# A change to a kernel

A Trainium2 kernel in Tile. Each change is traced through the code before it is run; then its result is given, and at the end why.

## The inputs

From the reference program:

~~~python
kernel_name = 'mk_decoder_preln_d1_seqx_r4_af1ab0'
~~~

The reference program's inputs, by name, type and shape:

~~~text
x: float32 [2, 512, 1024]
ctx_4096: float32 [2, 1024, 1024]
L0_attn_w_qkv: float32 [1536, 1024]
L0_attn_b_qkv: float32 [1536]
L0_attn_w_o: float32 [1024, 1024]
L0_attn_b_o: float32 [1024]
L0_xattn_x1_scale: float32 [1]
L0_xattn_x1_zp: float32 [1]
L0_xattn_x2_scale: float32 [1]
L0_xattn_x2_zp: float32 [1]
L0_ffn_W_org: float32 [1024, 1024]
L0_ffn_lora_down: float32 [8, 1024, 64]
L0_ffn_lora_up: float32 [8, 64, 1024]
L0_ffn_lora_keys: float32 [8, 128]
L0_ffn_Wq: float32 [128, 1024]
~~~

## The kernel

This version passes the check below.

~~~python
import math
from contextlib import ExitStack
import concourse.bass as bass
import concourse.tile as tile
from concourse import mybir
from concourse.masks import make_identity
from concourse._compat import with_exitstack
F32 = mybir.dt.float32
BF16 = mybir.dt.bfloat16
AF = mybir.ActivationFunctionType
ALU = mybir.AluOpType
AX = mybir.AxisListType
P = 128
B, S, D = 2, 512, 1024
NH, NKV, HD = 32, 8, 32
CTX = 1024
E, R = 8, 64
KD = 128
NT = S // P
NK = D // P
NC = NH * HD // P
KV = NKV * HD
EPS = 1e-5
QMIN, QMAX = 0.0, 255.0
ROUND = 1.5 * 2.0**23
MASKED = -1e20
BIG = 3.0e38
HALF = 128.0
IN_ORDER = {
    getattr(mybir.EngineType, n) for n in ('PE', 'DVE', 'Activation', 'Pool')
}
NS = 3
QUERIES = ((3,), (2,), (1, 0))
KEYS = ((0,), (1,), (2, 3))
SLOT_S = (3.4, 2.9, 3.8)
SLOT_T = (0.8, 1.6, 0.8)
SIDE = (3.4, 3.8, 3.2)
FILL_1 = 113.0
FILL_2 = 80.0
@with_exitstack
def kernel_body(
    ctx: ExitStack,
    tc: tile.TileContext,
    x: bass.AP,
    cx: bass.AP,
    wqT: bass.AP,
    wkvT: bass.AP,
    bqk: bass.AP,
    bv: bass.AP,
    woT: bass.AP,
    bo: bass.AP,
    qp: bass.AP,
    worgT: bass.AP,
    down: bass.AP,
    up: bass.AP,
    keysT: bass.AP,
    wqfT: bass.AP,
    cos: bass.AP,
    sin: bass.AP,
    out: bass.AP,
):
    nc = tc.nc
    ctx.enter_context(tc.manual_schedule(engines=IN_ORDER))
    stack = ctx.enter_context(ExitStack())
    pool = lambda name, bufs, on=stack, **kw: on.enter_context(tc.tile_pool(name=name, bufs=bufs, **kw))
    PSUM = bass.MemoryType.PSUM
    const = pool("const", 1)
    ring = pool("ring", 1)
    act = pool("act", 2)
    xres = pool("xres", 1)
    xnp = pool("xn", 2)
    small = pool("small", 2)
    ps_mm = pool("ps_mm", 3, space=PSUM)
    attn = ExitStack()
    kvp = pool("kv", 2, attn)
    qtp = pool("qt", 8, attn)
    rope = pool("rope", 1, attn)
    ptp = pool("pt", 1, attn)
    msp = pool("ms", 3, attn)
    rows = pool("rows", 2, attn)
    ps_sc = pool("ps_sc", 1, attn, space=PSUM)
    ps_pv = pool("ps_pv", 1, attn, space=PSUM)
    def constant(shape, name, dtype=F32):
        return const.tile(shape, dtype, tag=name, name=name)
    def load_x(dst, i):
        nc.sync.dma_start(dst, x[i * P : (i + 1) * P, :])
    xt = [xres.tile([P, D], F32, tag=f"x{t}", name=f"x0_{t}") for t in range(NT)]
    load_x(xt[0], 0)
    ident = constant([P, P], "ident")
    make_identity(nc, ident)
    identb = constant([P, P], "identb", BF16)
    nc.vector.tensor_copy(identb, ident)
    ones = constant([P, P], "ones")
    nc.gpsimd.memset(ones, 1.0)
    onesb = constant([P, P], "onesb", BF16)
    nc.gpsimd.memset(onesb, 1.0)
    power = constant([P, 1], "power")
    nc.gpsimd.memset(power, -0.5)
    mask = constant([P, S], "mask", BF16)
    nc.gpsimd.memset(mask, 0.0)
    nc.gpsimd.affine_select(
        out=mask[:, S - P :],
        in_=mask[:, S - P :],
        compare_op=ALU.is_ge,
        fill=MASKED,
        base=0,
        pattern=[[-1, P]],
        channel_multiplier=1,
    )
    spread = constant([P, P], "spread", BF16)
    nc.gpsimd.memset(spread, 1.0)
    for sign, base in ((1, -3), (-1, 5)):
        nc.gpsimd.affine_select(
            out=spread,
            in_=spread,
            compare_op=ALU.is_ge,
            fill=0.0,
            base=base,
            pattern=[[-32 * sign, 4], [0, 32]],
            channel_multiplier=sign,
        )
    terms = []
    for i in range(2):
        m = constant([P, NT, 4, 32], f"terms{i}", BF16)
        nc.gpsimd.memset(m, 0.0)
        terms.append(m)
    def load_tiles(src, name, cols, per, width, where):
        rows = src.shape[0]
        tiles = []
        for j in range(rows // P // per):
            w = where([P, per, width], f"{name}{j}")
            nc.sync.dma_start(
                w, src[j * per * P : (j + 1) * per * P, cols].rearrange("(c p) n -> p c n", p=P)
            )
            tiles.append(w)
        return lambda k: tiles[k // per][:, k % per, :]
    def load_rows(src, name, where):
        n = src.shape[1]
        return load_tiles(src, name, slice(0, n), 1024 // n, n, where)
    def ring_a(shape, name, dtype=F32):
        return ring.tile(shape, dtype, tag="a", bufs=4, name=name)
    def ring_b(shape, name, dtype=F32):
        return ring.tile(shape, dtype, tag="b", bufs=8, name=name)
    mm_pools = [ps_mm] * 3
    mm_count = [0]
    def mm(shape, name, dtype=F32):
        mm_count[0] += 1
        return mm_pools[mm_count[0] % len(mm_pools)].tile(shape, dtype, tag="mm", name=name)
    turn = [0]
    xn_done = []
    def evacuate(dst, src):
        turn[0] += 1
        if turn[0] % 2 or not xn_done or free[0]:
            nc.scalar.copy(dst, src)
        else:
            nc.vector.tensor_copy(dst, src)
    def moments(src, name):
        st = small.tile([P, 2, 6], F32, tag="bnst", name=f"st_{name}")
        for h in range(2):
            nc.vector.bn_stats(st[:, h, :], src[:, h * 512 : (h + 1) * 512])
        mv = small.tile([P, 2], F32, tag="mv", name=f"mv_{name}")
        nc.vector.bn_aggr(mv, st.rearrange("p a b -> p (a b)"))
        rstd = small.tile([P, 1], F32, tag="rstd", name=f"rstd_{name}")
        nc.vector.tensor_scalar(rstd, mv[:, 1:2], EPS, None, ALU.add)
        nc.gpsimd.tensor_tensor(rstd, rstd, power, ALU.pow)
        return mv[:, 0:1], rstd
    def normal(dst, src, mean, rstd):
        nc.vector.tensor_scalar(dst, src, mean, rstd, ALU.subtract, ALU.mult)
    def transpose_f32(dst, t, src, name):
        for g in range(NK // 4):
            ps = mm([P, 4, P], f"tr_{name}_{g}")
            for j in range(4):
                k = 4 * g + j
                nc.tensor.transpose(ps[:, j, :], src[:, k * P : (k + 1) * P], ident)
                yield 0.11
            evacuate(dst[g][:, :, t * P : (t + 1) * P], ps)
    now = [0.0]
    done = {}
    def finish(key):
        done[key] = now[0]
    def ready(key, us):
        return key in done and now[0] >= done[key] + us
    queue = []
    credit = [0.0]
    at = [0.0]
    def step():
        key, gen = queue[0]
        try:
            us = next(gen)
            if us is None:
                return False
            credit[0] -= us
            now[0] += us
        except StopIteration:
            queue.pop(0)
            if key[0] != "q" and key[0] != "k":
                finish(key)
        return True
    def may_start():
        key = queue[0][0]
        if key == "post":
            return at[0] >= NC + 1.5
        return key[0] != "q" or key[1] <= at[0] + NC - 2.25
    def fill(us):
        credit[0] += us
        while queue and credit[0] > 0 and may_start():
            if not step():
                credit[0] = min(credit[0], 3.0)
                break
    def need(key):
        while key not in done:
            if any(k == key for k, _ in queue):
                step()
            else:
                side_piece()
    soon, side = [], []
    spare = [0.0]
    free = [False]
    def piece(us, fn, key=None, where=side, apart=False):
        where.append((us, fn, key, apart))
        if free[0]:
            side_piece()
    def side_piece():
        us, fn, key, _ = (soon or side).pop(0)
        fn()
        spare[0] -= us
        if key:
            finish(key)
    def side_work(us):
        spare[0] = min(spare[0], 1.0) + us
        begun = False
        while soon or (side and not (begun and side[0][3])):
            if spare[0] <= 0:
                break
            begun = begun or not soon
            side_piece()
    def force(key):
        while key not in done:
            side_piece()
    swap = [i ^ 1 for i in range(32)]
    xT, kTs, vs, qTs, wo = {}, {}, {}, {}, []
    def rotate(dst, ps, bias_col, key):
        name = "_".join(map(str, key))
        bias = bqk_sb[:, bias_col : bias_col + 1]
        bias_swapped = bsw_sb[:, bias_col : bias_col + 1]
        def first():
            sh = rope.tile([P, S], F32, tag="sh", name=f"sh_{name}")
            nc.vector.stream_shuffle(sh, ps, swap)
            nc.vector.scalar_tensor_tensor(sh, sh, bias_swapped, sin_sb, ALU.add, ALU.mult)
            def second():
                nc.vector.scalar_tensor_tensor(dst, ps, bias, cos_sb, ALU.add, ALU.mult)
                nc.vector.tensor_tensor(dst, dst, sh, ALU.add)
            soon.insert(0, (1.5, second, key, False))
        piece(1.5, first, None, soon)
    def g_project(dst, b, w, bias_col, key):
        ps = mm([P, S], "pj_" + "_".join(map(str, key)))
        for k in range(NK):
            nc.tensor.matmul(ps, w(k), xT[b][k // 4][:, k % 4, :], start=(k == 0), stop=(k == NK - 1))
            yield 0.86
        rotate(dst, ps, bias_col, key)
    def g_k(b, c):
        if b not in kTs:
            kTs[b] = kvp.tile([P, 2, S], F32, tag="kT", name=f"kT{b}")
        yield from g_project(kTs[b][:, c, :], b, wk[c], NC + c, ("k", b, c))
    def g_q(b, c):
        qTs[b, c] = qtp.tile([P, S], F32, tag="qT", name=f"qT{b}_{c}")
        yield from g_project(qTs[b, c], b, wq[c], c, ("q", b * NC + c))
        if b == B - 1:
            wo_k = ring_b([P, D], f"wo{c}")
            nc.sync.dma_start(wo_k, woT[c * P : (c + 1) * P, :])
            wo.append(wo_k)
    def g_v(b, tiles=range(NT)):
        if b not in vs:
            vs[b] = kvp.tile([P, NT, KV], F32, tag="v", name=f"v{b}")
        for t in tiles:
            ps = mm([P, KV], f"v_{b}_{t}")
            for k in range(NK):
                nc.tensor.matmul(
                    ps,
                    xT[b][k // 4][:, k % 4, t * P : (t + 1) * P],
                    wv(k),
                    start=(k == 0),
                    stop=(k == NK - 1),
                )
                yield 0.43
            nc.vector.tensor_tensor(vs[b][:, t, :], ps, bv_sb, ALU.add)
    wv = load_tiles(wkvT, "wv", slice(KV, 2 * KV), 4, KV, ring_a)
    for t in range(1, NT):
        load_x(xt[t], t)
    bv_sb = constant([P, KV], "bv_sb")
    nc.sync.dma_start(bv_sb, bv.broadcast_to([P, KV]))
    wk = [load_tiles(wkvT, f"wk{c}_", slice(c * P, (c + 1) * P), NK, P, ring_a) for c in range(2)]
    bqk_sb = constant([P, NC + 2], "bqk_sb")
    nc.sync.dma_start(bqk_sb, bqk)
    cos_sb = constant([P, S], "cos_sb")
    nc.sync.dma_start(cos_sb, cos)
    sin_sb = constant([P, S], "sin_sb")
    nc.sync.dma_start(sin_sb, sin)
    wq = [load_tiles(wqT, f"wq{c}_", slice(c * P, (c + 1) * P), NK, P, ring_b) for c in range(2)]
    x1_raw = act.tile([P, NT, D], F32, tag="act", name="x1_raw")
    for t in range(NT):
        load_x(x1_raw[:, t, :], NT + t)
    wq += [load_tiles(wqT, f"wq{c}_", slice(c * P, (c + 1) * P), NK, P, ring_b) for c in range(2, NC)]
    qp_sb = constant([P, 4], "qp_sb")
    nc.sync.dma_start(qp_sb, qp.broadcast_to([P, 4]))
    keys_sb = constant([P, E], "keys_sb")
    nc.sync.dma_start(keys_sb, keysT)
    def load_bo(name):
        t = xnp.tile([P, D], F32, tag="xn", name=name)
        nc.scalar.dma_start(t, bo.broadcast_to([P, D]))
        return t
    def run(gen):
        for _ in gen:
            pass
    def halves(tile_):
        return [tile_[:, : NK // 2, :], tile_[:, NK // 2 :, :]]
    xT[0] = halves(act.tile([P, NK, S], F32, tag="act", name="xT0"))
    xn0 = []
    def norm_x0(t):
        xn0.append(xnp.tile([P, D], F32, tag="xn", name=f"xn_a{t}"))
        normal(xn0[t], xt[t], *moments(xt[t], f"a{t}"))
    norm_x0(0)
    norm_x0(1)
    for t in range(NT):
        run(transpose_f32(xT[0], t, xn0[t], f"a{t}"))
        if t + 2 < NT:
            norm_x0(t + 2)
        run(g_v(0, [t]))
    xn_done.append(True)
    bsw_sb = constant([P, NC + 2], "bsw_sb")
    nc.vector.stream_shuffle(bsw_sb, bqk_sb, swap)
    bo_sb = load_bo("bo0")
    def norm_x1(t):
        mean, rstd = moments(x1_raw[:, t, :], f"a{NT + t}")
        normal(x1_raw[:, t, :], x1_raw[:, t, :], mean, rstd)
    norm_x1(0)
    norm_x1(1)
    for c in range(2):
        run(g_k(0, c))
        need(("k", 0, c))
        norm_x1(2 + c)
    run(g_q(0, 0))
    need(("q", 0))
    def add_bo(xi, bo_sb):
        nc.vector.tensor_tensor(xi, xi, bo_sb, ALU.add)
    for t in range(NT):
        piece(1.4, lambda t=t: add_bo(xt[t], bo_sb))
    inv_s = constant([P, 2], "inv_s")
    nc.vector.reciprocal(inv_s[:, 0:1], qp_sb[:, 0:1])
    nc.vector.reciprocal(inv_s[:, 1:2], qp_sb[:, 2:3])
    z_off = constant([P, 2], "z_off")
    for w in range(2):
        nc.vector.tensor_scalar(
            z_off[:, w : w + 1], qp_sb[:, 2 * w + 1 : 2 * w + 2], -1.0, HALF, ALU.mult, ALU.add
        )
    s12 = constant([P, 1], "s12")
    nc.vector.tensor_tensor(s12, qp_sb[:, 0:1], qp_sb[:, 2:3], ALU.mult)
    zs = constant([P, 2], "zs")
    nc.vector.tensor_scalar(zs, z_off, s12, None, ALU.mult)
    zz = constant([P, 1], "zz")
    nc.vector.tensor_scalar(zz, z_off[:, 0:1], zs[:, 1:2], float(CTX), ALU.mult, ALU.mult)
    def g_x1():
        xT[1] = [
            act.tile([P, NK // 2, S], F32, tag="half", name=f"xT1_{h}") for h in range(2)
        ]
        for t in range(NT):
            yield from transpose_f32(xT[1], t, x1_raw[:, t, :], f"a{NT + t}")
    scale = 1.0 / math.sqrt(HD)
    stats, mT, invs, pts, pvs, oT = {}, {}, {}, {}, {}, {}
    def row(s):
        return slice(32 * s, 32 * s + 32)
    def scores(g, j):
        b, c = divmod(g, NC)
        if g not in stats:
            stats[g] = small.tile([P, NT, 4, 2], F32, tag="stats", name=f"stats{g}")
        sc = ps_sc.tile([P, 4, S], F32, tag="sc", name=f"sc{g}_{j}")
        parts = []
        at_col = 0
        for t in QUERIES[j]:
            klen = (t + 1) * P
            part = slice(at_col, at_col + klen)
            at_col += klen
            parts.append((t, klen, part))
            for s in range(4):
                nc.tensor.matmul(
                    sc[:, s, part],
                    qTs[b, c][row(s), t * P : (t + 1) * P],
                    kTs[b][row(s), c // 4, :klen],
                    start=True,
                    stop=True,
                )
        now[0] += 0.2 + 0.86 * at_col / S
        for s in range(4):
            for t, klen, part in parts:
                ms = msp.tile([P, S], F32, tag="ms", name=f"ms{g}_{t}_{s}")
                least = stats[g][:, t, s, 0:1]
                nc.vector.tensor_tensor_reduce(
                    out=ms[:, :klen],
                    in0=sc[:, s, part],
                    in1=mask[:, S - klen :],
                    scale=-scale,
                    scalar=BIG,
                    op0=ALU.add,
                    op1=ALU.min,
                    accum_out=least,
                )
                nc.scalar.activation(
                    ms[:, :klen],
                    ms[:, :klen],
                    AF.Exp,
                    bias=least,
                    scale=-1.0,
                    accum_out=stats[g][:, t, s, 1:2],
                )
    def split(g):
        st = stats.pop(g)
        nc.vector.reciprocal(st[:, :, :, 1], st[:, :, :, 1])
        nc.gpsimd.tensor_scalar(st[:, :, :, 0], st[:, :, :, 0], 1.0 / scale, None, ALU.mult)
        term = terms[g % 2][:, :, :, 0:6].rearrange("p t s (w i) -> p t s w i", i=3)
        nc.gpsimd.tensor_copy(term[..., 0], st)
        nc.gpsimd.tensor_tensor(st, st, term[..., 0], ALU.subtract)
        nc.gpsimd.tensor_copy(term[..., 1], st)
        nc.gpsimd.tensor_tensor(term[..., 2], st, term[..., 1], ALU.subtract)
    def turn_terms(g):
        ps = mm([P, NT, P], f"tm{g}", BF16)
        for t in range(NT):
            nc.tensor.transpose(
                ps[:, t, :], terms[g % 2][:, t, :, :].rearrange("p a b -> p (a b)"), identb
            )
        mT[g] = rows.tile([P, S], BF16, tag="mT", name=f"mT{g}")
        nc.scalar.copy(mT[g], ps.rearrange("p a b -> p (a b)"))
    def spread_sums(g):
        invs[g] = mm([P, S], f"inv{g}")
        nc.tensor.matmul(invs[g], spread, mT[g], start=True, stop=True)
    def keep_sums(g):
        inv_sb = rows.tile([P, S], F32, tag="inv", name=f"inv_sb{g}")
        nc.scalar.copy(inv_sb, invs[g])
        invs[g] = inv_sb
    def weights(g, j):
        b, c = divmod(g, NC)
        sc = ps_sc.tile([P, 4, S], F32, tag="sc", name=f"st{g}_{j}")
        parts = []
        n = 0
        for kb in KEYS[j]:
            parts.append((kb, slice(n, n + S - kb * P)))
            n += S - kb * P
        for kb, part in parts:
            for s in range(4):
                nc.tensor.matmul(
                    sc[:, s, part],
                    kTs[b][row(s), c // 4, kb * P : (kb + 1) * P],
                    qTs[b, c][row(s), kb * P :],
                    start=True,
                    stop=False,
                )
            for s in range(4):
                nc.tensor.matmul(
                    sc[:, s, part],
                    onesb[32 * s : 32 * s + 3, :],
                    mT[g][32 * s : 32 * s + 3, kb * P :],
                    start=False,
                    stop=True,
                )
        now[0] += 0.2 + 1.1 * n / S
        pt = ptp.tile([P, 4, n], F32, tag=f"pt{j}", name=f"pt{g}_{j}")
        nc.scalar.activation(pt, sc[:, :, :n], AF.Exp, scale=scale)
        for kb, part in parts:
            diagonal = pt[:, :, part.start : part.start + P]
            nc.gpsimd.affine_select(
                out=diagonal,
                in_=diagonal,
                compare_op=ALU.is_ge,
                fill=0.0,
                base=0,
                pattern=[[0, 4], [1, P]],
                channel_multiplier=-1,
            )
        pts[g, j] = pt, parts
    def attend(g, j):
        b, c = divmod(g, NC)
        if j == 0:
            pvs[g] = ps_pv.tile([P, S], F32, tag="pv", name=f"pv{g}")
        pt, parts = pts.pop((g, j))
        for kb, part in parts:
            for s in range(4):
                h = 4 * (c // 4) + s
                nc.tensor.matmul(
                    pvs[g][row(s), kb * P :],
                    vs[b][:, kb, h * HD : (h + 1) * HD],
                    pt[:, s, part],
                    start=(kb == 0),
                    stop=(kb == NT - 1),
                )
        now[0] += 0.3 + 0.86 * parts[-1][1].stop / S
        if j == NS - 1:
            if c == 0:
                oT[b] = act.tile([P, NC, S], F32, tag="act", name=f"oT{b}")
            nc.vector.tensor_tensor(oT[b][:, c, :], pvs.pop(g), invs.pop(g), ALU.mult)
    q1T, x3T, q2, corr, xs, hs = {}, {}, {}, {}, {}, {}
    row_sum = {}
    def load_ctx(b, bufs, dst, where=None):
        width = bufs[0].shape[-1]
        parts = [(k, c) for k in range(CTX // P) for c in range(0, D, width)]
        n = len(parts)
        def load(i):
            if i < n:
                k, c = parts[i]
                nc.sync.dma_start(bufs[i % len(bufs)], cx[b][k * P : (k + 1) * P, c : c + width])
        def scaled(i):
            r = bufs[i % len(bufs)]
            nc.scalar.activation(r, r, AF.Identity, bias=qp_sb[:, 3:4], scale=inv_s[:, 1:2])
        def rounded(i):
            k, c = parts[i]
            if c == 0:
                q2[b, k] = dst(k)
            r = bufs[i % len(bufs)]
            nc.vector.tensor_scalar(r, r, QMIN, QMAX, ALU.max, ALU.min)
            nc.vector.tensor_scalar(
                q2[b, k][:, c : c + width], r, ROUND, ROUND + HALF, ALU.add, ALU.subtract
            )
        def begin():
            for i in range(len(bufs)):
                load(i)
        if where is not None:
            begin()
            for i in range(n):
                where.append(lambda i=i: scaled(i))
                where.append(lambda i=i: (rounded(i), load(i + len(bufs))))
        else:
            piece(0.1, begin)
            piece(0.1, lambda: None, None, side, True)
            for i in range(n):
                piece(0.3, lambda i=i: scaled(i), None, side, True)
                piece(1.5, lambda i=i: (rounded(i), load(i + len(bufs))), None, side, True)
    def g_columns(b):
        corr[b] = const.tile([P, D], F32, tag="corr", name=f"corr{b}")
        for h in range(2):
            cols = slice(h * 512, (h + 1) * 512)
            ps = mm([P, 512], f"cs{b}_{h}")
            for k in range(CTX // P):
                nc.tensor.matmul(
                    ps, onesb, q2[b, k][:, cols], start=(k == 0), stop=(k == CTX // P - 1)
                )
                yield 0.22
            nc.scalar.activation(corr[b][:, cols], ps, AF.Identity, scale=zs[:, 0:1])
    def g_tokens(b, t, h, terms_, name, how):
        cols = slice(h * 512, (h + 1) * 512)
        ps = mm([P, 512], f"{name}{b}_{t}_{h}")
        for k, (l, r) in enumerate(terms_):
            nc.tensor.matmul(
                ps, l[:, t * P : (t + 1) * P], r[:, cols], start=(k == 0), stop=(k == len(terms_) - 1)
            )
            yield 0.22 if how == "ctx" else 0.86
        xh = xs[b][t][:, cols]
        if how == "ctx":
            nc.vector.scalar_tensor_tensor(xh, ps, s12, xh, ALU.mult, ALU.add)
        else:
            nc.vector.tensor_tensor(xh, xh, ps, ALU.add)
    a1, corrections = {}, {}
    def quantize_rows(b, t):
        name = f"b{b}_{t}"
        xi = xs[b][t]
        got = {}
        def begin():
            got["m"] = moments(xi, name)
        def scaled():
            mean, rstd = got["m"]
            nc.vector.tensor_scalar(rstd, rstd, inv_s[:, 0:1], None, ALU.mult)
            off = small.tile([P, 1], F32, tag="off", name=f"off_{name}")
            nc.vector.scalar_tensor_tensor(off, mean, rstd, qp_sb[:, 1:2], ALU.mult, ALU.subtract)
            got["x"] = xnp.tile([P, D], F32, tag="xn", name=f"xn_{name}")
            nc.vector.tensor_scalar(got["x"], xi, rstd, off, ALU.mult, ALU.subtract)
        def rounded():
            xn = got["x"]
            nc.vector.tensor_scalar(xn, xn, QMIN, QMAX, ALU.max, ALU.min)
            a = small.tile([P, D], BF16, tag="a1", name=f"a1_{name}")
            nc.vector.tensor_scalar(a, xn, ROUND, ROUND + HALF, ALU.add, ALU.subtract)
            a1[b, t] = a
            got["t"] = small.tile([P, 1], F32, tag="total", bufs=NT, name=f"total_{name}")
            nc.scalar.activation(xn, a, AF.Copy, accum_out=got["t"])
        def corrected():
            total = got["t"]
            nc.vector.tensor_scalar(total, total, zs[:, 1:2], zz, ALU.mult, ALU.add)
            nc.vector.scalar_tensor_tensor(xi, xi, total, corr[b], ALU.add, ALU.add)
        piece(1.9, begin)
        piece(1.5, scaled, None, side, True)
        piece(1.5, rounded, ("a1", b, t))
        corrections[b, t] = corrected
    def g_turn_a(b, t):
        force(("a1", b, t))
        if b not in q1T:
            q1T[b] = act.tile([P, NK, S], BF16, tag="half", name=f"q1T{b}")
        ps = mm([P, NK, P], f"ta{b}_{t}", BF16)
        for k in range(NK):
            nc.tensor.transpose(ps[:, k, :], a1[b, t][:, k * P : (k + 1) * P], identb)
            yield 0.06
        evacuate(q1T[b][:, :, t * P : (t + 1) * P], ps)
    x3 = {}
    def norm_rows(b, t):
        got = {}
        def begin():
            got["m"] = moments(xs[b][t], f"c{b}_{t}")
        def end():
            x3[b, t] = xnp.tile([P, D], F32, tag="xn", name=f"xn_c{b}_{t}")
            normal(x3[b, t], xs[b][t], *got["m"])
        piece(1.9, begin)
        piece(1.0, end, ("x3", b, t), side, True)
    xsums, xsum = {}, {}
    turned = [0] * B
    def g_turn_x(b, t):
        force(("x3", b, t))
        if b not in x3T:
            x3T[b] = act.tile([P, NK, S], F32, tag="act", name=f"x3T{b}")
            xsums[b] = small.tile([P, NT, NK], F32, tag="xsums", name=f"xsums{b}")
        yield from transpose_f32(halves(x3T[b]), t, x3.pop((b, t)), f"c{b}_{t}")
        nc.vector.tensor_reduce(
            xsums[b][:, t, :], x3T[b][:, :, t * P : (t + 1) * P], AX.X, ALU.add
        )
        turned[b] += 1
        if turned[b] == NT:
            xsum[b] = small.tile([P, NK], F32, tag="xsum", name=f"xsum{b}")
            nc.vector.tensor_reduce(
                xsum[b], xsums[b].rearrange("p t k -> p k t"), AX.X, ALU.add
            )
    coefs = {}
    NE = E * R // P
    kscale = 1.0 / (S * math.sqrt(KD))
    def g_route(b, wqf):
        psq = mm([P, 1], f"psq{b}")
        for k in range(NK):
            nc.tensor.matmul(
                psq, wqf(k), xsum[b][:, k : k + 1], start=(k == 0), stop=(k == NK - 1)
            )
            yield 0.25
        qcol = small.tile([P, 1], F32, tag="qcol", name=f"qcol{b}")
        nc.vector.tensor_copy(qcol, psq)
        qrep = small.tile([P, P], F32, tag="a1", name=f"qrep{b}")
        nc.vector.tensor_scalar(qrep, ones, qcol, None, ALU.mult)
        coefs[b] = qrep
    def g_route2(b):
        pss = mm([P, E], f"pss{b}")
        nc.tensor.matmul(pss, coefs[b], keys_sb, start=True, stop=True)
        yield 0.3
        rmax = small.tile([P, 1], F32, tag="rmax", name=f"rmax{b}")
        nc.vector.tensor_reduce(rmax, pss, AX.X, ALU.max)
        nc.vector.tensor_scalar(rmax, rmax, -kscale, None, ALU.mult)
        ex = small.tile([P, E], F32, tag="ex", name=f"ex{b}")
        rden = small.tile([P, 1], F32, tag="rden", name=f"rden{b}")
        nc.scalar.activation(ex, pss, AF.Exp, bias=rmax, scale=kscale, accum_out=rden)
        nc.vector.reciprocal(rden, rden)
        coef = small.tile([P, NE], F32, tag="coef", name=f"coef{b}")
        pairs = ex.rearrange("p (j e) -> p j e", e=2)
        for e in range(2):
            half = slice(e * R, (e + 1) * R)
            nc.vector.tensor_scalar(
                coef[half, :], pairs[half, :, e], rden[half, :], None, ALU.mult
            )
        coefs[b] = coef
    tail = {}
    def g_hidden(b, j, wdown):
        if j % 2 == 0:
            hs[b, j // 2] = tail["hs"]([P, 2, S], f"hs{b}_{j // 2}")
        ps = mm([P, S], f"h{b}_{j}")
        for k in range(NK):
            nc.tensor.matmul(
                ps,
                wdown(k)[:, j * P : (j + 1) * P],
                x3T[b][:, k, :],
                start=(k == 0),
                stop=(k == NK - 1),
            )
            yield 0.86
        nc.scalar.activation(hs[b, j // 2][:, j % 2, :], ps, AF.Copy, scale=coefs[b][:, j : j + 1])
    units = []
    w = {}
    late = []
    def unit(key, deps, fn):
        units.append((key, deps, fn))
    def load(key, deps, fn):
        def run():
            w[key[0]] = fn()
            return iter(())
        unit(key, deps, run)
    tiles = range(NT)
    def all_of(name, b):
        return [((name, b, t, h), 0.0) for t in tiles for h in range(2)]
    def W(b, t, h):
        yield from g_tokens(b, t, h, [(oT[b][:, k, :], wo[k]) for k in range(NC)], "wo", "")
        if h:
            quantize_rows(b, t)
    def C(b, t):
        corrections.pop((b, t))()
        spare[0] -= 1.6
        for h in range(2):
            yield from g_tokens(
                b, t, h, [(q1T[b][:, k, :], q2[b, k]) for k in range(NK)], "ct", "ctx"
            )
        norm_rows(b, t)
    sums = {}
    def weight_sums():
        n = NK // 2
        left, right = slice(0, 512), slice(512, D)
        lower = lambda k, cols: w["org"](k)[:, cols]
        upper = lambda k, cols: w["org"](k + n)[:, cols]
        def two(name):
            sums[name] = [tail["t"]([P, 2, 512], f"{name}_{i}") for i in range(2)]
        def of(name, k):
            return sums[name][k // 2][:, k % 2, :]
        def minus(out_, a_, b_):
            nc.vector.tensor_tensor(out_, a_, b_, ALU.subtract)
        first = [lambda: two("T1")]
        first += [lambda k=k: minus(of("T1", k), lower(k, right), lower(k, left)) for k in range(n)]
        then = [lambda: two("T2")]
        then += [lambda k=k: minus(of("T2", k), upper(k, right), of("T1", k)) for k in range(n)]
        then += [lambda k=k: minus(lower(k, right), upper(k, right), lower(k, right)) for k in range(n)]
        then += [lambda: two("T4")]
        then += [lambda k=k: minus(of("T4", k), upper(k, left), of("T2", k)) for k in range(n)]
        return first, then, of
    def base_by_quarters(b, t_sum):
        n = NK // 2
        a_ = lambda i, j: x3T[b][:, j * n : (j + 1) * n, i * 256 : (i + 1) * 256]
        b_ = lambda i, j: lambda k: w["org"](i * n + k)[:, j * 512 : (j + 1) * 512]
        part = lambda name: lambda k: t_sum(name, k)
        if "S" not in sums:
            sums["S"] = act.tile([P, 2, n, 256], F32, tag="half", name="S")
        s_ = [sums["S"][:, i, :, :] for i in range(2)]
        def product(name, lhs, rhs):
            ps = [mm([P, 512], f"wb{name}{b}_{i}") for i in range(2)]
            for i in range(2):
                for k in range(n):
                    nc.tensor.matmul(
                        ps[i],
                        lhs[:, k, i * P : (i + 1) * P],
                        rhs(k),
                        start=(k == 0),
                        stop=(k == n - 1),
                    )
                    yield 0.86
            return ps
        def add(i, j, ps):
            for h in range(2):
                xh = xs[b][2 * i + h][:, j * 512 : (j + 1) * 512]
                nc.vector.tensor_tensor(xh, xh, ps[h], ALU.add)
        combine = nc.vector.tensor_tensor
        combine(s_[0], a_(1, 0), a_(1, 1), ALU.add)
        combine(s_[1], s_[0], a_(0, 0), ALU.subtract)
        more = tail["hs"]([P, 2, 512], f"more{b}")
        more = [more[:, i, :] for i in range(2)]
        ps = yield from product(1, a_(0, 0), b_(0, 0))
        for h in range(2):
            nc.scalar.copy(more[h], ps[h])
        add(0, 0, ps)
        ps = yield from product(2, a_(0, 1), b_(1, 0))
        add(0, 0, ps)
        ps = yield from product(5, s_[0], part("T1"))
        combine(s_[0], a_(0, 1), s_[1], ALU.subtract)
        add(1, 1, ps)
        add(0, 1, ps)
        ps = yield from product(6, s_[1], part("T2"))
        combine(s_[1], a_(0, 0), a_(1, 0), ALU.subtract)
        for h in range(2):
            combine(more[h], more[h], ps[h], ALU.add)
        add(0, 1, more)
        ps = yield from product(3, s_[0], b_(1, 1))
        add(0, 1, ps)
        ps = yield from product(7, s_[1], b_(0, 1))
        for h in range(2):
            combine(more[h], more[h], ps[h], ALU.add)
        add(1, 0, more)
        add(1, 1, more)
        ps = yield from product(4, a_(1, 1), part("T4"))
        add(1, 0, ps)
    def store(b, t):
        i = b * NT + t
        nc.sync.dma_start(out[i * P : (i + 1) * P, :], xs[b][t])
    def up_and_out(b, t, h):
        terms_ = [(hs[b, j // 2][:, j % 2, :], w["up"](j)) for j in range(NE)]
        yield from g_tokens(b, t, h, terms_, "up", "")
        if h and b == B - 1:
            store(b, t)
    def chain_units(b, turn_us, ct_us, x_us, apart_us=0.0):
        unit(("cs", b), [(("q2", b), 3.0)], lambda: g_columns(b))
        for t in tiles:
            unit(("A", b, t), [(("a1", b, t), turn_us)], lambda t=t: g_turn_a(b, t))
            unit(
                ("C", b, t),
                [(("A", b, t), ct_us), (("cs", b), 1.5)]
                + [(("C", b, t - 1), apart_us)] * (t > 0 and apart_us > 0.0),
                lambda t=t: C(b, t),
            )
            unit(("X", b, t), [(("x3", b, t), x_us)] + all_of("W", b), lambda t=t: g_turn_x(b, t))
    def w_units(b):
        for t in tiles:
            for h in range(2):
                unit(("W", b, t, h), [], lambda t=t, h=h: W(b, t, h))
    def g_post():
        while units:
            for i, (key, deps, fn) in enumerate(units):
                if all(ready(*d) for d in deps):
                    break
            else:
                if not free[0]:
                    yield None
                    continue
                i = min(
                    range(len(units)),
                    key=lambda i: sum(d[0] not in done for d in units[i][1]),
                )
                key, deps, fn = units[i]
                for d, _ in deps:
                    force(d)
            units.pop(i)
            yield from fn()
            finish(key)
            for _ in range(2):
                if free[0] and late:
                    late.pop(0)()
    def q_work(i):
        return (("q", i), g_q(i // NC, i % NC))
    queue += [q_work(1), q_work(2), ("x1", g_x1()), q_work(3), ("v1", g_v(1)), (("k", 1, 0), g_k(1, 0))]
    queue += [q_work(i) for i in range(4, NC + 1)]
    queue += [(("k", 1, 1), g_k(1, 1))] + [q_work(i) for i in range(NC + 1, B * NC)]
    q2_tiles = {}
    def into(b):
        def dst(k):
            if k % 2 == 0:
                q2_tiles[b, k // 2] = (ring_a if b == 0 else tail["q2"])(
                    [P, 2, D], f"q2_{b}_{k // 2}", BF16
                )
            return q2_tiles[b, k // 2][:, k % 2, :]
        return dst
    fill(3.0)
    spare[0] = credit[0] = 0.0
    last = B * NC
    slots = sum(SLOT_S) + sum(SLOT_T)
    rate = FILL_1 / (NC * slots + SLOT_S[0] + SLOT_T[0] + SLOT_S[1] + SLOT_T[1])
    for g in range(last + 1):
        for j in range(NS):
            at[0] = g + j / NS
            if g == NC + 1 and j == 2:
                rate = FILL_2 / ((NC - 1) * slots + SLOT_S[2] + SLOT_T[2])
            if g < last:
                if j == 0:
                    need(("q", g))
                    if g == NC:
                        need(("k", 1, 0))
                    if g == NC + NC // 2:
                        need(("k", 1, 1))
                scores(g, j)
            fill(rate * SLOT_S[j])
            if j == 1 and g:
                spread_sums(g - 1)
            now_kb = (g - 2, NS - 1) if j == 0 else (g - 1, j - 1)
            last_kb = (g - 2, j + 1) if j < 2 else (g - 1, 0)
            if now_kb[0] >= 0:
                weights(*now_kb)
            if last_kb[0] >= 0:
                attend(*last_kb)
            if j == 1 and g:
                keep_sums(g - 1)
            side_work(SIDE[j])
            if j == 0 and g:
                turn_terms(g - 1)
            fill(rate * SLOT_T[j])
        if g < last:
            split(g)
        if g == 2:
            raws = [xnp.tile([P, D], F32, tag="xn", name=f"ctx_raw{i}") for i in range(2)]
            load_ctx(0, raws, into(0))
            piece(0.1, lambda: None, ("q2", 0))
        if g == NC - 1:
            xs[0] = xt
            chain_units(0, 2.0, 1.5, 2.0)
            w_units(0)
            queue.append(("post", g_post()))
    weights(last - 1, NS - 1)
    attend(last - 1, NS - 2)
    attend(last - 1, NS - 1)
    while soon or side:
        side_piece()
    attn.close()
    free[0] = True
    tailp = pool("tail", 1)
    ps_tail = pool("ps_tail", 5, space=PSUM)
    mm_pools[:] = [ps_mm, ps_tail, ps_tail, ps_mm, ps_tail, ps_tail, ps_mm, ps_tail]
    def in_tail(tag, bufs):
        return lambda shape, name, dtype=F32: tailp.tile(shape, dtype, tag=tag, bufs=bufs, name=name)
    tail["q2"] = tail["t"] = in_tail("t", 6)
    tail["hs"] = in_tail("hs", 2)
    tail_x = in_tail("x1", 4)
    tail_up = in_tail("up", 4)
    tail_qf = in_tail("qf", 1)
    xs[1] = []
    bo_sb = load_bo("bo1")
    for t in range(NT):
        xi = tail_x([P, D], f"x1_{t}")
        load_x(xi, NT + t)
        xs[1].append(xi)
    raws = [tail["t"]([P, D], f"raw{i}") for i in range(2)]
    for t in range(NT):
        late.append(lambda t=t: add_bo(xs[1][t], bo_sb))
    load_ctx(1, raws, into(1), late)
    late.append(lambda: finish(("q2", 1)))
    rest = units[:]
    units.clear()
    chain_units(1, 5.0, 3.0, 8.0, 7.0)
    units.extend(rest)
    load(("qf",), [], lambda: load_rows(wqfT, "wqf", tail_qf))
    load(("down",), [(("C", 0, t), 0.0) for t in tiles], lambda: load_rows(down, "down", ring_a))
    load(("up",), [], lambda: load_rows(up, "up", tail_up))
    def begin_sums():
        w["org"] = load_rows(worgT, "worg", ring_b)
        w["T"] = weight_sums()
        return iter(())
    def first_sums():
        late.extend(w["T"][0])
        return iter(())
    def other_sums():
        late.extend(w["T"][1])
        return iter(())
    def base_unit(b):
        while late:
            late.pop(0)()
        yield from base_by_quarters(b, w["T"][2])
        if b == 0:
            for t in tiles:
                store(b, t)
    def route_units(b):
        all_x = [(("X", b, t), 5.0) for t in tiles]
        unit(("R1", b), all_x + [(("qf",), 8.0)], lambda: g_route(b, w["qf"]))
        unit(("R2", b), [(("R1", b), 4.0)], lambda: g_route2(b))
    def hidden_units(b):
        for j in range(NE):
            deps = [(("R2", b), 0.0), (("down",), 8.0)]
            unit(("H", b, j), deps, lambda j=j: g_hidden(b, j, w["down"]))
    def up_units(b):
        for t in tiles:
            for h in range(2):
                deps = [(("H", b, NE - 1), 2.0), (("up",), 8.0)]
                unit(("U", b, t, h), deps, lambda t=t, h=h: up_and_out(b, t, h))
    route_units(0)
    route_units(1)
    unit(("org",), all_of("W", 1), begin_sums)
    unit(("T1",), [(("org",), 14.0), (("q2", 1), 0.0)], first_sums)
    unit(("T",), [(("C", 1, t), 0.0) for t in tiles] + [(("T1",), 0.0)], other_sums)
    w_units(1)
    hidden_units(0)
    up_units(0)
    for b in range(B):
        deps = [(("X", b, t), 4.0) for t in tiles] + [(("T",), 0.0)]
        unit(("B", b), deps, lambda b=b: base_unit(b))
    hidden_units(1)
    up_units(1)
    queue.append(("post", g_post()))
    while queue:
        step()
    for fn in late:
        fn()
_OUTS = [((B * S, D), "float32")]
def _layout(i):
    import numpy as np
    f32 = np.float32
    w, bias = np.asarray(i["L0_attn_w_qkv"]), np.asarray(i["L0_attn_b_qkv"])
    heads = [4 * (4 * (c // 4) + s) + c % 4 for c in range(NC) for s in range(4)]
    perm = np.concatenate([np.arange(h * HD, (h + 1) * HD) for h in heads])
    qd = NH * HD
    inv_freq = 1.0 / np.power(f32(10000.0), np.arange(0, HD, 2, dtype=f32) / f32(HD))
    ang = np.arange(S, dtype=f32)[None, :] * inv_freq.astype(f32)[:, None]
    cos = np.tile(np.repeat(np.cos(ang), 2, axis=0), (P // HD, 1))
    sign = np.tile(np.array([-1.0, 1.0], f32), P // 2)[:, None]
    sin = np.tile(np.repeat(np.sin(ang), 2, axis=0), (P // HD, 1)) * sign
    qk_bias = np.concatenate([bias[:qd][perm], bias[qd : qd + KV]])
    given = {
        "x": np.asarray(i["x"]).reshape(B * S, D),
        "ctx": np.asarray(i["ctx_4096"]),
        "wqT": w[:qd][perm].T,
        "wkvT": w[qd:].T,
        "bqk": qk_bias.reshape(NC + 2, P).T,
        "bv": bias[qd + KV :].reshape(1, KV),
        "woT": np.asarray(i["L0_attn_w_o"]).T[perm],
        "bo": np.asarray(i["L0_attn_b_o"]).reshape(1, D),
        "qp": np.concatenate(
            [np.asarray(i[f"L0_xattn_{n}"]).reshape(1) for n in ("x1_scale", "x1_zp", "x2_scale", "x2_zp")]
        ).reshape(1, 4),
        "worgT": np.asarray(i["L0_ffn_W_org"]).T,
        "down": np.asarray(i["L0_ffn_lora_down"]).transpose(1, 0, 2).reshape(D, E * R),
        "up": np.asarray(i["L0_ffn_lora_up"]).reshape(E * R, D),
        "keysT": np.asarray(i["L0_ffn_lora_keys"]).T,
        "wqfT": np.asarray(i["L0_ffn_Wq"]).T,
        "cos": cos.astype(f32),
        "sin": sin.astype(f32),
    }
    return {f"in_{n}_dram": np.ascontiguousarray(a) for n, a in given.items()}
def kernel(**inputs):
    import numpy as _np
    import concourse.bacc as _bacc
    import concourse.tile as _tile
    from concourse import mybir as _mybir
    from concourse.bass_utils import run_bass_kernel_spmd as _run
    nc = _bacc.Bacc("TRN2", target_bir_lowering=False, num_devices=1)
    arrays = _layout(inputs)
    args = []
    for name, a in arrays.items():
        args.append(nc.dram_tensor(name, a.shape, _mybir.dt.from_np(a.dtype), kind="ExternalInput").ap())
    for i, (shape, dtype) in enumerate(_OUTS):
        dt = _mybir.dt.from_np(_np.dtype(dtype))
        args.append(nc.dram_tensor(f"out_{i}_dram", shape, dt, kind="ExternalOutput").ap())
    with _tile.TileContext(nc) as tc:
        kernel_body(tc, *args)
    r = _run(nc, [arrays], core_ids=[0])
    return r.results[0]["out_0_dram"].reshape(B, S, D)
~~~

## The check

Each version is built for the chip and then run in the instruction-level simulator with its race detector on. The run must end, and the outputs must be finite and agree with the reference within bounds. A version can fail by a data race, a semaphore race, a deadlock, NaN or inf, wrong values, a read of memory that it has not written, or a refusal by the build. The simulator fills memory that was never written with NaN and refuses most reads of bytes that still belong to an earlier tile. Tile gives a tile its slot at its first write; tiles of one tag take their slots in the order in which the code first writes them, while other ready work may be reordered; a deadlock over slots is found when the kernel is built. The race detector takes semaphore waits and drains, with what follows from them, as order. Queue order serves between TensorE's matmuls and transposes, except in the row-tile case below; on another engine it does not order a compute instruction's write after an earlier compute instruction's read, whatever the distance. It also counts as data races, when nothing orders them, two engines on one PSUM bank and 32-partition quadrant, reads included; two matmuls from different row tiles of one tiling mode into one bank and quadrant; and two Pool instructions in which different Q7 cores both read or both write the same 16 partitions, the cores being counted from each operand's start partition. A wait on an engine's compute instruction covers its earlier compute instructions. Most reads of SBUF or PSUM bytes last written under another tensor's name are refused, padding included.

## Change 1, to the kernel above

~~~diff
--- before.py
+++ after.py
@@ -770,14 +770,14 @@
         add(1, 1, more)
         ps = yield from product(4, a_(1, 1), part("T4"))
         add(1, 0, ps)
-    def store(b, t):
+    def store(b, t, cols):
         i = b * NT + t
-        nc.sync.dma_start(out[i * P : (i + 1) * P, :], xs[b][t])
+        nc.sync.dma_start(out[i * P : (i + 1) * P, cols], xs[b][t][:, cols])
     def up_and_out(b, t, h):
         terms_ = [(hs[b, j // 2][:, j % 2, :], w["up"](j)) for j in range(NE)]
         yield from g_tokens(b, t, h, terms_, "up", "")
-        if h and b == B - 1:
-            store(b, t)
+        if b == B - 1:
+            store(b, t, slice(h * 512, (h + 1) * 512))
     def chain_units(b, turn_us, ct_us, x_us, apart_us=0.0):
         unit(("cs", b), [(("q2", b), 3.0)], lambda: g_columns(b))
         for t in tiles:
@@ -813,7 +813,7 @@
             yield from fn()
             finish(key)
             for _ in range(2):
-                if free[0] and late:
+                if late and ("W", 1, 0, 0) in done:
                     late.pop(0)()
     def q_work(i):
         return (("q", i), g_q(i // NC, i % NC))
@@ -924,7 +924,7 @@
         yield from base_by_quarters(b, w["T"][2])
         if b == 0:
             for t in tiles:
-                store(b, t)
+                store(b, t, slice(0, D))
     def route_units(b):
         all_x = [(("X", b, t), 5.0) for t in tiles]
         unit(("R1", b), all_x + [(("qf",), 8.0)], lambda: g_route(b, w["qf"]))
@@ -947,7 +947,7 @@
     hidden_units(0)
     up_units(0)
     for b in range(B):
-        deps = [(("X", b, t), 4.0) for t in tiles] + [(("T",), 0.0)]
+        deps = [(("X", b, t), 4.0) for t in tiles] + all_of("U", 0) + [(("T",), 0.0)]
         unit(("B", b), deps, lambda b=b: base_unit(b))
     hidden_units(1)
     up_units(1)
~~~

### Trace

1. Hunks in order.
 - `store` takes `cols` and copies one column range of `xs[b][t]` to the same columns of `out`.
 - `up_and_out` for b=1 stores each 512-column half after its own tokens.
 - `g_post` pops `late` only once `("W", 1, 0, 0)` is in `done`, instead of from the start of the tail. This moves the `add_bo` of batch 1, the context quantisation (tag `t`, six slots), and the release of `bo1` (tag `xn`, two slots).
 - The batch 0 store passes `slice(0, D)`.
 - `("B", b)` gains `all_of("U", 0)`, which concerns `more{b}` and `hs` (tag `hs`, two slots).

2. Half stores. `out[i*P:(i+1)*P, cols]` and `xs[b][t][:, cols]` are both [128, 512] fp32, on the sync queue, SBUF to DRAM. The Trainium skill's minimum run for line rate is 512 B, and each row here is 2048 B. The last writer of half h is `nc.vector.tensor_tensor(xh, xh, ps, ALU.add)` in `g_tokens`, traced before the store, so Tile puts a wait there. The other half is disjoint. Both halves of all four t are stored, so no output is left unwritten.

3. Could a batch 1 half be stored before its base product is added? U(1) needs `("H", 1, 3)`, which needs R2(1), then R1(1), which needs every X(1,t). B also needs X(1,t), and stands before H(1) in `units`. After X(1,3), R1(1) takes 2.0 us and R2(1) 0.3; B wants 4.0 us, so H(1,0) can slip in (6.88 us). After that B(0) and B(1) are ready and come first, provided T and U(0) are done (step 7). U(1) follows H(1,3), hence B(1).

4. `late` now starts after W(1,0,0). Is `bo` added before the row statistics are taken? `finish(key)` runs before the pop loop, so W(1,0,0) itself triggers two pops: `add_bo` of t=0 and t=1. `("W",1,0,1)` calls `quantize_rows(1, 0)`, whose pieces run at once because `free[0]` is true; its `moments` therefore see `bo`. After that unit at the latest t=2 and t=3 are popped, well before W(1,2,1). Adding attention output to half 0 first and `bo` second gives the same sum up to rounding.

5. Does the loop still get going, or does `force` pop an empty list? W(1) units have no deps, so the `else` branch cannot be reached before they run. `late` holds 4 + 16 + 1 = 21 entries (eight context parts, two entries each). From W(1,0,0) on there are 8 W units and 4 A(1) units whose only dep, `a1`, is met inside W. That is 12 units, 24 pops, so `finish(("q2", 1))` is reached before cs(1) or T1 could be chosen with a missing key. H(0), U(0) and `org` add more pops.

6. `bo1` now keeps one `xn` slot longer. Slots come from a free pool, so other `xn` tiles must share the remaining slot. Suppose C(0,2) and C(0,3) are left for the tail: x3(0,3) is written on DVE only after X(0,2) has read x3(0,2). Does PE reach X(0,2)? C(0,3) lasts about 3.5 us, X(0,2) asks 2.0 us and stands earlier in the list, so it is the next unit. Its transposes need only x3(0,2) and `mm` slots, of which there are eight. DVE is blocked meanwhile, but X evacuates through `nc.scalar.copy`, since `free[0]` is set. No circle.
 If a W(0,3,1) is left as well, its `xn` may wait for x3(0,0), and ACT then waits for the DVE. X(0,0) follows on PE and needs just two PSUM slots before x3(0,0) is released. This closes too. How many batch 0 units remain is set by the modelled clock and cannot be formed exactly.
 At W(1,0,1), `xn(1,0)` uses the slot that `bo1` does not hold; its last user is ACT's accumulate, so `add_bo` of t=2 behind it on DVE still arrives.

7. `more{b}` and `hs`. hs0_0 and hs0_1 fill both slots until U(0) has read them. If B(0) went before U(0), ACT would wait at `nc.scalar.copy(more[h], ps[h])` for PE reads placed behind B. The later `q2` makes that order worth asking about, and `all_of("U", 0)` rules it out. The keys match `unit(("U", b, t, h), ...)`. U(0) depends on H(0), R2(0), `up` and `down`, none of which needs B, so there is no cycle of deps.
 With H(1,0) ahead of B(0), hs1_0 takes one slot and more0 the other; more1 takes more0's after B(0), and hs1_1 after B(1). Two H(1) units ahead would still share hs1_0. Closed. Filler H(0) and U(0), about 55 us, is used up while the C(1) units stand 7 us apart, so U(0) is done around or before X(1,3).

8. Other tags that feel the later C(1). `a1` has two slots: after W(1,0,1), W(1,1,0) lasts 6.9 us, past A's 5.0, so A(1,0) comes before a1(1,2) is written. `total` has four slots, one per t, so all four quantisations may precede C(1,0). `corr1` is written later than before, when corr0's readers are further along. Tag `t`: two raws and four `q2` tiles make six; T1 needs `("q2", 1)`, and T2 and T4 need all of C(1).

9. T ordering: T1 needs `org` + 14 us and `q2`; T needs C(1,t). The C(1) units span at least 21 us of spacing after cs(1), so T comes by about C(1,3), before X(1,3) + 4. `base_unit` drains `late` before using T1, T2 and T4, so no sum tile is read unwritten.

10. Weighing. No fault was found. The riskiest new access is the delayed `add_bo` with `bo1` in an `xn` slot; it closes by `finish(key)` ahead of the pops and by X preceding later C units in `units`. The `more` slot is closed by `all_of("U", 0)`. What remains is a slot deadlock in a schedule that could not be counted in full. The forecast is that it passes.

Verdict before the run: it passes the check (chance of passing: 73 in 100).

### Result

The version passed the check.

## Why change 1 passed

A near version deadlocked:

~~~text
DeadlockException: Deadlock detected!
Tile more0_4149 (needed by I-4160, InstTensorCopy from kernel.py::751) is waiting for a slot of tag 'hs' of pool 'tail' (bufs=2); all of that tag's slots are held by hs0_0_3935, hs0_1_4061.
If the tiles on a line above must be live at the same time, raise bufs= for their tag or give some of them another tag.
  line 1008, in kernel: with _tile.TileContext(nc) as tc:
~~~

From that version to this one:

~~~diff
--- before.py
+++ after.py
@@ -948,5 +948,5 @@
     up_units(0)
     for b in range(B):
-        deps = [(("X", b, t), 4.0) for t in tiles] + [(("T",), 0.0)]
+        deps = [(("X", b, t), 4.0) for t in tiles] + all_of("U", 0) + [(("T",), 0.0)]
         unit(("B", b), deps, lambda b=b: base_unit(b))
     hidden_units(1)
~~~

The place most easily broken is tag `hs` of pool `tail`, with two slots. `hs0_0` and `hs0_1` hold both until the batch 0 `up_and_out` units have read them, and `tail["hs"]([P, 2, 512], f"more{b}")` wants a third.

The near version differs only in lacking `all_of("U", 0)`. Its message has `more0_4149` waiting at an InstTensorCopy, likely `nc.scalar.copy(more[h], ps[h])`, with both slots held by `hs0_0_3935` and `hs0_1_4061`. In the manual in-order schedule, the releasing PE reads then stand behind B(0)'s work, whose PSUM cannot drain.

U(0) precedes B in `units`, so by the code B goes first only while U(0) is not ready: after H(0,3) it must still pass `("H", b, NE - 1), 2.0`. No U(0) unit had run by then. `all_of("U", 0)` makes B wait for all eight. No U(0) dependency leads to B, so no cycle of units arises.

The original kernel also lacks this dependency. What protected it was its unit order under the modelled clock, with `late` popped from the tail's start.

The slot rule comes from the message and from Tile's slots. The half stores are disjoint and follow their DVE adds. A simulator pass settles nothing about the chip.

The trace in hindsight. The forecast was right, and step 7 decided it: it found the exact slot conflict and the line that closes it.

Step 7 errs in "so U(0) is done around or before X(1,3)". The schedules agree until B(0) is chosen. B(0) needs T, hence C(1,3), and no U(0) unit had run by then. X(1,3) stands ahead of U(0) in `units` and asks 8.0 us from C(1,3), which at most three U(0) units of 3.44 us can fill, so most of U(0) (8 × 4 × 0.86 = 27.52 us in all) came after X(1,3).

Step 3's "B also needs X(1,t)" holds for B(1) alone: `("X", b, t)` makes B(0) ask only for X(0,t), so without `all_of("U", 0)` B(0) is free to go as soon as T is done, even before X(1,3).

Step 9's "at least 21 us of spacing" is not enforced: the fallback in `g_post` counts missing keys and ignores times.

These counts hold: 21 `late` entries, 55.04 us of H(0) and U(0), 6.88 us per W unit.

The pass settles the doubt over `bo1` in `xn` and the uncounted schedule for this build; step 6 rested on that uncounted clock.

To carry over. When a change shifts when units run in a manually scheduled Tile kernel, check each tag with few slots: where a unit first writes a new tile of the tag and the reads that release its slots could stand behind that unit's work, an explicit dependency on the units that make those reads rules the deadlock out; list order and modelled times alone do not ensure it.
